# A change to a kernel

A Trainium2 kernel in raw Bass. Each change is traced through the code before it is run; then its result is given, and at the end why.

## The inputs

From the reference program:

~~~python
kernel_name = 'mk_decoder_preln_d1_seqx_r8_062bf8'
~~~

The reference program's inputs, by name, type and shape:

~~~text
x: float32 [32, 128, 128]
ctx_2048: float32 [32, 128, 256]
mask_BxS2_fk1: float32 [32, 128]
L0_attn_w_qs: float32 [128, 1024]
L0_attn_w_ks: float32 [128, 1024]
L0_attn_w_vs: float32 [128, 1024]
L0_attn_w_rel_pos_k: float32 [192, 1024]
L0_attn_rel_embed_bias: float32 [1, 8, 1, 128]
L0_attn_rel_pos_bias: float32 [1, 8, 1, 128]
L0_attn_w_out: float32 [1024, 128]
L0_attn_b_out: float32 [128]
L0_xattn_W_src: float32 [256, 256]
L0_xattn_b_src: float32 [256]
L0_xattn_W_tgt: float32 [128, 128]
L0_xattn_b_tgt: float32 [128]
L0_xattn_W_out: float32 [128, 256]
L0_xattn_b_out: float32 [128]
L0_ffn_Wqkv: float32 [6, 128, 3072]
L0_ffn_q_scale: float32 [6, 64]
L0_ffn_k_scale: float32 [6, 64]
L0_ffn_Wo: float32 [6, 1024, 128]
L0_ffn_ln_g: float32 [6, 128]
L0_ffn_ln_b: float32 [6, 128]
L0_ffn_W1: float32 [6, 128, 682]
L0_ffn_b1: float32 [6, 682]
L0_ffn_W2: float32 [6, 341, 128]
L0_ffn_b2: float32 [6, 128]
~~~

## The kernel

This version passes the check below. Parts that the changes do not touch are left out, as marked.

~~~python
import math
import numpy as np
import concourse.bass as bass
import concourse.mybir as mybir
from concourse.alu_op_type import AluOpType as ALU
from contextlib import ExitStack
F32 = mybir.dt.float32
BF16 = mybir.dt.bfloat16
F32R = mybir.dt.float32r
ACT = mybir.ActivationFunctionType
X_AXIS = mybir.AxisListType.X
B, T, D = 32, 128, 128
H0, DK = 8, 128
NF = 192
NR = 2 * T - 1
CTX = 256
HX, DX = 8, 16
LAYERS, HL, DL = 6, 16, 64
WINDOW = 32
INNER = HL * DL
FF = int(D * 4 * 2 / 3)
G = 4
UNITS = B * HL // G
QUAD = 4
QUADS = B // QUAD
NQ = QUAD * T
FF_CHUNKS = [(0, 128), (128, 128), (256, FF - 256)]
OUT_CHUNKS = INNER // 128
EPS = 1e-5
MASKED = -1e30
SCORE_SCALE0 = DK ** -0.5
SCORE_SCALEX = DX ** -0.5
QK_SCALE = 8.0
# ... lines 34 to 57 left out
    half = np.arange(0, DL, 2, dtype=f)
    inv_freq = f(1.0) / f(10000.0) ** (half / f(DL))
    t = np.arange(T, dtype=f)
    freqs = t[:, None] * inv_freq[None, :]
    freqs = np.concatenate([freqs, freqs], -1)
    base = (half + f(0.4 * DL)) / f(1.4 * DL)
    power = (t - f(T // 2)) / f(WINDOW // 2)
    scale = base[None, :] ** power[:, None]
    scale = np.concatenate([scale, scale], -1)
    cos, sin = np.cos(freqs), np.sin(freqs)
    sign = np.concatenate([np.ones(DL // 2, f), -np.ones(DL // 2, f)])[None, :]
    q = f(QK_SCALE) * scale
    k = f(1.0) / scale
    return np.ascontiguousarray(np.stack([cos * q, cos * k, sin * q * sign, sin * k * sign], 1).astype(f))
def band_mask():
    i, j = np.arange(T)[:, None], np.arange(T)[None, :]
    return np.where((j <= i) & (j >= i - WINDOW), 0.0, MASKED).astype(np.float32)
def head_rows():
    return (np.arange(D)[:, None] // DX == np.arange(HX)[None, :]).astype(np.float32)
CONSTANTS = {
    "pos_feats": positional_features, "rotary": rotary_tables, "band": band_mask, "head_rows": head_rows,
    "eye": lambda: np.eye(128, dtype=np.float32),
}
def pipeline(eng, units, period, max_skew, emit, peeled=1, peeled_last=0, done=0, beside=None):
    bodies = units // period
    for i in range(peeled):
        for k in range(max(0, done - i * period), period):
            emit(k, i, lambda d, i=i, k=k: 0 <= i * period + k - d < units)
    with eng.Fori(peeled, bodies - peeled_last) as i:
        for k in range(period):
            emit(k, i, lambda d: True)
    for i in range(bodies - peeled_last, bodies):
        for k in range(period):
            emit(k, i, lambda d, i=i, k=k: i * period + k - d < units)
    for k in range(max_skew):
        emit(k, bodies, lambda d, k=k: k - d < 0)
        if beside:
            beside(k)
def reused(first, k, d, depth):
    return not (isinstance(first, int) and first + k - d < depth)
def build(nc, x, ctx_in, mask, w_qs, w_ks, w_vs, w_rel, emb_bias, pos_bias, w_out0, b_out0,
# ... lines 99 to 102 left out
    with ctx:
        def sb(name, shape, dt=F32):
            return ctx.enter_context(nc.sbuf_tensor(name, shape, dt))
        def pb(name):
            return ctx.enter_context(nc.psum_tensor(name, [128, 512], F32))
        def sem(name):
            return ctx.enter_context(nc.semaphore(name))
# ... lines 110 to 128 left out
        bank_pair = ctx.enter_context(nc.psum_tensor("bank_pair", [128, 2, 512], F32))
        banks += [bank_pair[:, 0, :], bank_pair[:, 1, :]]
        pos_scratch = nc.dram_tensor("pos_scratch", [2, T * H0 * NR + NR], F32, kind="Internal").ap()
# ... lines 132 to 142 left out
        def wait_apart(eng, semaphore, value):
            eng.wait_ge(semaphore, value)
            eng.sem_inc(passed[id(eng)], 1)
        part1 = ExitStack()
        def sb1(name, shape, dt=F32):
            return part1.enter_context(nc.sbuf_tensor(name, shape, dt))
        A_w = sb1("A_w", [128, H0, 128])
        C_w = (sb1("C_hi", [128, H0, NR], F32R), sb1("C_lo", [128, H0, NR], F32R))
        M_w = (sb1("M_hi", [128, H0, 128], F32R), sb1("M_lo", [128, H0, 128], F32R))
        u_b = sb1("u_b", [128, H0])
        pos_c = sb1("pos_c", [128, H0, NR])
        srcT = sb1("srcT", [128, 2, 2 * D])
        tgtT = sb1("tgtT", [128, D])
        outxT = sb1("outxT", [128, 2, D])
        btgt = sb1("btgt", [128, 1])
        bk = sb1("bk", [128, 1])
        bv_row = sb1("bv_row", [128, D])
        bo0_row = sb1("bo0_row", [128, D])
        box_row = sb1("box_row", [128, D])
        heads = sb1("heads", [128, HX])
        mrow = sb1("mrow", [128, B, T])
        mcol = sb1("mcol", [128, B])
        setup = ExitStack()
        def sbs(name, shape, dt=F32):
            return setup.enter_context(nc.sbuf_tensor(name, shape, dt))
        wq_raw = sbs("wq_raw", [128, H0 * DK])
        wk_raw = sbs("wk_raw", [128, H0 * DK])
        wv_raw = sbs("wv_raw", [128, H0 * DK])
        wo_raw = sbs("wo_raw", [128, H0, D])
        rel_a = sbs("rel_a", [128, H0 * DK])
        rel_b = sbs("rel_b", [NF - 128, H0 * DK])
        feat_a = sbs("feat_a", [128, NR])
        feat_b = sbs("feat_b", [NF - 128, NR])
        eb = sbs("eb", [128, H0])
        pbias = sbs("pbias", [128, H0])
        src_raw = sbs("src_raw", [128, 2, CTX])
        tgt_raw = sbs("tgt_raw", [128, D])
        outx_raw = sbs("outx_raw", [128, 2 * D])
# ... lines 181 to 193 left out
        REST_LOADS = [
# ... lines 195 to 205 left out
        def setup_order(prepare, products):
            prepare(0)
            for h in range(H0):
                if h + 1 < H0:
                    prepare(h + 1)
                products(h)
        def setup_tensor(pe):
            n = [0]
            def group(results):
                if n[0] >= 4:
                    pe.wait_ge(setup_ev, n[0] - 3)
                for out_ap, lhsT, rhs, start, stop, tr in results(banks[n[0] % 4]):
                    last = nc.tensor.matmul(out_ap, lhsT, rhs, start=start, stop=stop, is_transpose=tr)
                last.then_inc(setup_pe, 1)
                n[0] += 1
            def prepare(h):
                group(lambda bank: [(bank[:, 128 * j:128 * j + 128], w[:, h * DK:(h + 1) * DK], ident[:, :], True, True, True)
                                    for j, w in enumerate((wq_raw, wk_raw, wv_raw))])
                group(lambda bank: [(bank[:, 0:NR], rel_a[:, h * DK:(h + 1) * DK], feat_a[:, :], True, False, None),
                                    (bank[:, 0:NR], rel_b[:, h * DK:(h + 1) * DK], feat_b[:, :], False, True, None)])
            def products(h):
                pe.wait_ge(setup_ev, 4 * h if h else 2)
                pe.wait_ge(setup_cp, h + 1)
                w = wT[:, h % 2]
                group(lambda bank: [(bank[:, 0:128], w[:, 0, :], w[:, 1, :], True, True, None),
                                    (bank[:, 128:256], w[:, 2, :], wo_raw[:, h, :], True, True, None),
                                    (bank[:, 256:257], w[:, 1, :], eb[:, h:h + 1], True, True, None)])
                group(lambda bank: [(bank[:, 0:NR], w[:, 0, :], relT[:, h % 2, :], True, True, None),
                                    (bank[:, 256:256 + NR], pb_rep[:, h % 2, :], relT[:, h % 2, :], True, True, None)])
# ... lines 235 to 244 left out
        def setup_vector(dve):
            n = [0]
            def take(copies):
                dve.wait_ge(setup_pe, n[0] + 1)
                copies(banks[n[0] % 4]).then_inc(setup_ev, 1)
                n[0] += 1
            def prepare(h):
                take(lambda bank: nc.vector.tensor_copy(wT[:, h % 2], bank[:, 0:384].rearrange("p (j n) -> p j n", j=3)))
                take(lambda bank: nc.vector.tensor_copy(relT[:, h % 2, :], bank[:, 0:NR]))
                nc.vector.tensor_copy(pb_rep[:, h % 2, :], pbias[:, h:h + 1].to_broadcast([128, 128])).then_inc(setup_cp, 1)
            def products(h):
                def first(bank):
                    nc.vector.tensor_scalar(A_w[:, h, :], bank[:, 0:128], SCORE_SCALE0, None, ALU.mult)
                    nc.vector.tensor_copy(u_b[:, h:h + 1], bank[:, 256:257])
                    nc.vector.tensor_copy(M_w[0][:, h, :], bank[:, 128:256]).then_inc(setup_hi, 1)
                    dve.wait_ge(setup_hi, 2 * h + 1)
                    return nc.vector.tensor_tensor(M_w[1][:, h, :], bank[:, 128:256], M_w[0][:, h, :].bitcast(F32), ALU.subtract)
                def second(bank):
                    nc.vector.tensor_scalar(C_w[0][:, h, :], bank[:, 0:NR], SCORE_SCALE0, None, ALU.mult).then_inc(setup_hi, 1)
                    nc.vector.tensor_copy(pos_c[:, h, :], bank[:, 256:256 + NR])
                    dve.wait_ge(setup_hi, 2 * h + 2)
                    return nc.vector.scalar_tensor_tensor(C_w[1][:, h, :], bank[:, 0:NR], SCORE_SCALE0, C_w[0][:, h, :].bitcast(F32),
                                                          ALU.mult, ALU.subtract)
                take(first)
                take(second)
            def last(bank):
                nc.vector.tensor_copy(tgtT[:, :], bank[:, 0:128])
                nc.vector.tensor_copy(outxT[:, :, :], bank[:, 128:384].rearrange("p (c n) -> p c n", c=2))
                return nc.vector.tensor_copy(mcol[:, :], bank[:, 384:384 + B])
# ... lines 274 to 278 left out
            dve.wait_ge(loaded_rest, 16 * len(REST_LOADS))
            nc.vector.tensor_copy(band_bf[:, :, :], band_f[:, :].unsqueeze(1).to_broadcast([128, 2, T])).then_inc(const_cast, 1)
        SETUP_RESULTS = 4 * H0 + 2
        setup.close()
# ... lines 283 to 293 left out
        xhT_hi = sb1("xhT_hi", [128, 2, T], F32R)
        xhT_lo = sb1("xhT_lo", [128, 2, T], F32R)
        GT = sb1("GT", [128, 2, H0, T])
        pos_sb = sb1("pos_sb", [128, H0, NR])
        sc = sb1("sc", [128, 2, H0, T])
        Y = sb1("Y", [128, 2, H0, D])
        pT = sb1("pT", [128, H0, T])
        nmax = sb1("nmax", [128, 2, H0])
        rsum = sb1("rsum", [128, 2, H0])
        rinv = sb1("rinv", [128, 2, H0])
        xb = sb1("xb", [128, 2, D])
        x1 = sb1("x1", [128, 2, D])
        x1b = sb1("x1b", [128, 2, D])
        xh2 = sb1("xh2", [128, 2, D])
        xh2T = sb1("xh2T", [128, 2, T])
        ctx_sb = sb1("ctx_sb", [128, 2, CTX])
        ctxT = sb1("ctxT", [128, 2, T])
        kT = sb1("kT", [128, T])
        kexp = sb1("kexp", [128, HX, T])
        v2 = sb1("v2", [128, 2, HX, DX + 1])
        q2T = sb1("q2T", [128, T])
        madd = sb1("madd", [128, T])
        p2 = sb1("p2", [128, 2, HX, T])
        p2T = sb1("p2T", [128, HX, T])
        nmax2 = sb1("nmax2", [128, 2, HX])
        r2 = sb1("r2", [128, HX])
        upd = sb1("upd", [128, D])
        updT = sb1("updT", [128, T])
        zh = sb1("zh", [128, D])
        S1 = {n: sem("a_" + n) for n in (
            "stats1 mean1 shift1 rstd1 xh xhT_mm xhT_hi xhT xhT_lo G_mm G pos_mm pos pos_stored shifted_in S_mm summed nmax exp psum rinv pn "
            "pT_mm pT Y_mm Y o_mm xb x1 x1b stats2 mean2 shift2 rstd2 xh2 xh2T_mm xh2T ctx_in ctxT_mm ctxT K_mm KV_mm kv kT v2b v2 kexp q2_mm max2 q2T "
            "madd S2_mm summed2 nmax2 exp2 p2T_mm p2T o2_mm r2 upd updT_mm updT out2_mm x2 stats3 mean3 shift3 rstd3 zh zT_mm zT").split()}
        YB = [banks[0], banks[1]]
        W0 = [banks[2], banks[3]]
        POS_PS = W0 + YB
        W1b = [banks[4], banks[5]]
        SMALL_T = banks[6][:, 0:128]
        CTX_T = banks[6][:, 128:384]
        KQ_PS = banks[6][:, 384:512]
        V_PS = banks[7][:, 0:128]
        O_PS = banks[7][:, 128:256]
        O2_PS = banks[0][:, 0:HX * (DX + 1)]
        HALF = H0 // 2
# ... lines 338 to 355 left out
        def shifted_view(slot):
            v = pos_scratch[slot, T - 1:T]
            return bass.AP(v.tensor, v.offset, [[H0 * NR - 1, T], [NR, H0], [1, T]])
        def split_product(out_ap, lhsT, rhs):
            nc.tensor.matmul(out_ap, lhsT[1], rhs[0], start=True, stop=False)
            nc.tensor.matmul(out_ap, lhsT[0], rhs[1], start=False, stop=False)
            return nc.tensor.matmul(out_ap, lhsT[0], rhs[0], start=False, stop=True)
        def part1_tensor(pe):
            def emit(k, i, on):
# ... lines 365 to 367 left out
                if on(0):
                    pe.wait_ge(S1["xh"], u0 + 1)
                    if reused(first, k, 0, 2):
                        pe.wait_ge(S1["q2T"], u0 - 1)
                    elif reused(first, k, 0, 1):
                        pe.wait_ge(S1["xhT"], u0)
                    nc.tensor.transpose(SMALL_T, xh[:, i0, :], ident[:, :]).then_inc(S1["xhT_mm"], 1)
                if on(1):
# ... lines 376 to 378 left out
                    else:
                        pe.wait_ge(S1["q2T"], u1)
                    for c in range(2):
                        last = nc.tensor.transpose(CTX_T[:, c * 128:c * 128 + 128], ctx_sb[:, i1, c * 128:c * 128 + 128], ident[:, :])
# ... lines 383 to 397 left out
                if on(3):
# ... lines 399 to 401 left out
                    elif on(2):
                        pe.wait_ge(S1["q2T"], u1)
                    else:
                        pe.wait_ge(S1["updT"], u2)
                    nc.tensor.transpose(SMALL_T, zh[:, :], ident[:, :]).then_inc(S1["zT_mm"], 1)
                if on(0):
                    for h in range(H0):
                        if h % HALF == 0:
                            pe.wait_ge(S1["pos"], 4 * u0 + 1 + h // HALF)
                        last = nc.tensor.matmul(W0[h // HALF][:, h % HALF * 128:h % HALF * 128 + 128], A_w[:, h, :], xhT[:, i0, :], start=True, stop=True)
                    last.then_inc(S1["G_mm"], 1)
# ... lines 413 to 478 left out
                    pe.wait_ge(S1["kv"], u1 + 1)
                    if on(2):
                        pe.wait_ge(S1["updT"], u2 + 1)
                    nc.tensor.transpose(SMALL_T, xh2[:, i1, :], ident[:, :]).then_inc(S1["xh2T_mm"], 1)
                if on(2):
                    pe.wait_ge(S1["updT"], u2 + 1)
                    if on(1):
                        pe.wait_ge(S1["x1"], u1 + 1)
                    else:
                        pe.wait_ge(S1["x2"], u2)
                    nc.tensor.matmul(O_PS, xh2T[:, i2, :], outxT[:, 0, :], start=True, stop=False)
                    nc.tensor.matmul(O_PS, updT[:, :], outxT[:, 1, :], start=False, stop=True).then_inc(S1["out2_mm"], 1)
                if on(1):
                    pe.wait_ge(S1["xh2T"], u1 + 1)
                    nc.tensor.matmul(KQ_PS, tgtT[:, :], xh2T[:, i1, :], start=True, stop=True).then_inc(S1["q2_mm"], 1)
                    pe.wait_ge(S1["q2T"], u1 + 1)
                    pe.wait_ge(S1["kexp"], u1 + 1)
                    pe.wait_ge(S1["pT"], u1 + 1)
                    for j in range(2):
                        last = nc.tensor.matmul(W1b[j][:, :], q2T[:, :], kexp[:, HALF * j:HALF * (j + 1), :].rearrange("p h n -> p (h n)"), start=True, stop=True)
                    last.then_inc(S1["S2_mm"], 1)
            pipeline(pe, B, 2, 3, emit, peeled=2)
        def part1_scalar(act):
            def emit(k, i, on):
                first = 2 * i
                u0, u1, u2, u3 = first + k, first + k - 1, first + k - 2, first + k - 3
                i0, i1, i2 = k % 2, (k - 1) % 2, k % 2
                if on(0):
                    act.wait_ge(S1["xhT_mm"], u0 + 1)
                    if reused(first, k, 0, 2):
                        act.wait_ge(S1["Y_mm"], u0 - 1)
                    nc.scalar.activation(xhT_hi[:, i0, :], SMALL_T, ACT.Copy).then_inc(S1["xhT_hi"], 1)
                    nc.scalar.activation(xhT[:, i0, :], SMALL_T, ACT.Copy).then_inc(S1["xhT"], 1)
                if on(1):
                    act.wait_ge(S1["ctxT_mm"], u1 + 1)
                    if reused(first, k, 1, 1):
                        act.wait_ge(S1["KV_mm"], u1)
                    nc.scalar.activation(ctxT[:, :, :].rearrange("p c n -> p (c n)"), CTX_T, ACT.Copy).then_inc(S1["ctxT"], 1)
# ... lines 517 to 562 left out
        def part1_vector(dve):
            def batch(u):
                return bass.ds(u, 1)
            def norm_stats(src, st, mv, which, u):
                nc.vector.bn_stats(st, src).then_inc(S1["stats" + which], 1)
                wait_apart(dve, S1["stats" + which], u + 1)
                nc.vector.bn_aggr(mv, st).then_inc(S1["mean" + which], 1)
            def first_norm(u, j, again):
                xin = x_all[:, batch(u), :].rearrange("p a n -> p (a n)")
                norm_stats(xin, st1[:, j, :], mv1[:, j, :], "1", u)
                dve.wait_ge(S1["rstd1"], u + 1)
                if again:
                    dve.wait_ge(S1["xhT_mm"], u - 1)
                nc.vector.tensor_scalar(xh[:, j, :], xin, mv1[:, j, 0:1], rs1[:, j, :], ALU.subtract, ALU.mult).then_inc(S1["xh"], 1)
            def emit(k, i, on):
                first = 2 * i
                u0, u1, u2 = first + k, first + k - 1, first + k - 2
                i0, i1, i2 = k % 2, (k - 1) % 2, k % 2
                def pos_pair(pr):
                    dve.wait_ge(S1["pos_mm"], 4 * u0 + pr + 1)
                    nc.vector.tensor_tensor(pos_sb[:, 2 * pr:2 * pr + 2, :].rearrange("p h n -> p (h n)"), POS_PS[pr][:, 0:2 * NR],
                                            pos_c[:, 2 * pr:2 * pr + 2, :].rearrange("p h n -> p (h n)"), ALU.add).then_inc(S1["pos"], 1)
                def sum_scores(j):
                    part = sc[:, i0, HALF * j:HALF * (j + 1), :].rearrange("p h n -> p (h n)")
                    return nc.vector.tensor_tensor(part, W0[j][:, :], part, ALU.add)
                if on(2):
                    dve.wait_ge(S1["S2_mm"], u2 + 1)
                    dve.wait_ge(S1["madd"], u2 + 1)
                    if reused(first, k, 2, 2):
                        dve.wait_ge(S1["p2T_mm"], u2 - 1)
                    for j in range(2):
                        last = nc.vector.tensor_tensor(p2[:, i2, HALF * j:HALF * (j + 1), :], W1b[j][:, :].rearrange("p (h n) -> p h n", h=HALF),
                                                       madd[:, :].unsqueeze(1).to_broadcast([128, HALF, T]), ALU.add)
                    last.then_inc(S1["summed2"], 1)
                    dve.wait_ge(S1["summed2"], u2 + 1)
                    nc.vector.tensor_reduce(r2max[:, :], p2[:, i2, :, :], X_AXIS, ALU.max, negate=True).then_inc(S1["max2"], 1)
                    dve.wait_ge(S1["max2"], u2 + 1)
                    if reused(first, k, 2, 2):
                        dve.wait_ge(S1["exp2"], u2 - 1)
                    nc.vector.tensor_scalar(nmax2[:, i2, :], r2max[:, :], SCORE_SCALEX, None, ALU.mult).then_inc(S1["nmax2"], 1)
                if on(0):
                    if reused(first, k, 0, 1):
                        dve.wait_ge(S1["pos_stored"], 16 * u0)
                    for pr in range(3):
                        pos_pair(pr)
                if on(1):
                    dve.wait_ge(S1["exp"], u1 + 1)
                    if reused(first, k, 1, 2):
                        dve.wait_ge(S1["pn"], u1 - 1)
                    nc.vector.reciprocal(rinv[:, i1, :], rsum[:, i1, :]).then_inc(S1["rinv"], 1)
                if on(0):
# ... lines 614 to 621 left out
                if on(1):
                    mr = mrow[:, batch(u1), :].rearrange("p a n -> p (a n)")
                    dve.wait_ge(S1["K_mm"], u1 + 1)
                    if reused(first, k, 1, 1):
                        dve.wait_ge(S1["kexp"], u1)
                    nc.vector.scalar_tensor_tensor(kT[:, :], KQ_PS, bk[:, :], mr, ALU.add, ALU.mult).then_inc(S1["kv"], 1)
                    if reused(first, k, 1, 2):
                        dve.wait_ge(S1["o2_mm"], u1 - 1)
                    vdst = v2[:, i1, :, 0:DX]
                    dve.wait_ge(S1["KV_mm"], u1 + 1)
                    nc.vector.tensor_tensor(vdst, V_PS.rearrange("p (h n) -> p h n", h=HX), bv_row[:, :].rearrange("p (h n) -> p h n", h=HX), ALU.add).then_inc(S1["v2b"], 1)
                    nc.vector.tensor_scalar(madd[:, :], mr, 0.0, MASKED, ALU.is_equal, ALU.mult).then_inc(S1["madd"], 1)
                    dve.wait_ge(S1["v2b"], u1 + 1)
                    nc.vector.tensor_scalar(vdst, vdst, mcol[:, batch(u1)], None, ALU.mult).then_inc(S1["v2"], 1)
                if on(-1):
                    first_norm(u0 + 1, (k + 1) % 2, reused(first, k, -1, 2))
                if on(2):
                    o2 = O2_PS.rearrange("p (h n) -> p h n", h=HX)
                    dve.wait_ge(S1["o2_mm"], u2 + 1)
                    nc.vector.reciprocal(r2[:, :], o2[:, :, DX]).then_inc(S1["r2"], 1)
                    dve.wait_ge(S1["r2"], u2 + 1)
                    if reused(first, k, 2, 1):
                        dve.wait_ge(S1["updT_mm"], u2)
                    nc.vector.tensor_tensor(upd[:, :].rearrange("p (h n) -> p h n", h=HX), o2[:, :, 0:DX],
                                            r2[:, :].unsqueeze(2).to_broadcast([128, HX, DX]), ALU.mult).then_inc(S1["upd"], 1)
                if on(1):
                    dve.wait_ge(S1["o_mm"], u1 + 1)
                    dve.wait_ge(S1["xb"], u1 + 1)
                    if reused(first, k, 1, 2):
                        dve.wait_ge(S1["x1b"], u1 - 1)
                    nc.vector.tensor_tensor(x1[:, i1, :], O_PS, xb[:, i1, :], ALU.add).then_inc(S1["x1"], 1)
                    wait_apart(dve, S1["x1"], u1 + 1)
                    norm_stats(x1[:, i1, :], st2[:, i1, :], mv2[:, i1, :], "2", u1)
# ... lines 655 to 658 left out
                if on(1):
                    dve.wait_ge(S1["rstd2"], u1 + 1)
                    if reused(first, k, 1, 2):
                        dve.wait_ge(S1["xh2T_mm"], u1 - 1)
                    nc.vector.tensor_scalar(xh2[:, i1, :], x1[:, i1, :], mv2[:, i1, 0:1], rs2[:, i1, :], ALU.subtract, ALU.mult).then_inc(S1["xh2"], 1)
                if on(0):
                    sum_scores(1).then_inc(S1["summed"], 1)
                if on(1):
                    dve.wait_ge(S1["q2_mm"], u1 + 1)
                    if reused(first, k, 1, 1):
                        dve.wait_ge(S1["S2_mm"], u1)
                    nc.vector.scalar_tensor_tensor(q2T[:, :], KQ_PS, btgt[:, :], mr, ALU.add, ALU.mult).then_inc(S1["q2T"], 1)
                if on(2):
                    dve.wait_ge(S1["out2_mm"], u2 + 1)
                    dve.wait_ge(S1["x1b"], u2 + 1)
                    xout = x_all[:, batch(u2), :].rearrange("p a n -> p (a n)")
                    nc.vector.tensor_tensor(xout, O_PS, x1b[:, i2, :], ALU.add).then_inc(S1["x2"], 1)
                    wait_apart(dve, S1["x2"], u2 + 1)
                    norm_stats(xout, st3[:, i2, :], mv3[:, i2, :], "3", u2)
# ... lines 678 to 680 left out
                if on(2):
                    dve.wait_ge(S1["rstd3"], u2 + 1)
                    if reused(first, k, 2, 1):
                        dve.wait_ge(S1["zT_mm"], u2)
                    nc.vector.tensor_scalar(zh[:, :], xout, mv3[:, i2, 0:1], rs3[:, i2, :], ALU.subtract, ALU.mult).then_inc(S1["zh"], 1)
            first_norm(0, 0, False)
            pipeline(dve, B, 2, 2, emit, peeled=2, peeled_last=1)
        r2max = sb1("r2max", [128, HX])
        def part1_pool(pool):
            def rstd(mv, rs, which, u):
                wait_apart(pool, S1["mean" + which], u + 1)
                nc.gpsimd.tensor_scalar(rs, mv[:, 1:2], EPS, 0.0, ALU.add, ALU.add).then_inc(S1["shift" + which], 1)
                pool.wait_ge(S1["shift" + which], u + 1)
                nc.gpsimd.tensor_tensor(rs, rs, neg_half[:, 0:1], ALU.pow).then_inc(S1["rstd" + which], 1)
            def first_norm(u, j):
                rstd(mv1[:, j, :], rs1[:, j, :], "1", u)
            def emit(k, i, on):
                first = 2 * i
                u0, u1, u2 = first + k, first + k - 1, first + k - 2
                i1, i2 = (k - 1) % 2, k % 2
                if on(0):
                    pool.wait_ge(S1["xhT"], u0 + 1)
                    if reused(first, k, 0, 2):
                        pool.wait_ge(S1["Y_mm"], u0 - 1)
                    nc.gpsimd.tensor_tensor(xhT_lo[:, k % 2, :], xhT[:, k % 2, :], xhT_hi[:, k % 2, :].bitcast(F32), ALU.subtract).then_inc(S1["xhT_lo"], 1)
                if on(1):
                    pool.wait_ge(S1["rinv"], u1 + 1)
                    nc.gpsimd.tensor_tensor(sc[:, i1, :, :], sc[:, i1, :, :], rinv[:, i1, :].unsqueeze(2).to_broadcast([128, H0, T]), ALU.mult).then_inc(S1["pn"], 1)
                    nc.gpsimd.tensor_tensor(xb[:, i1, :], x_all[:, bass.ds(u1, 1), :].rearrange("p a n -> p (a n)"), bo0_row[:, :], ALU.add).then_inc(S1["xb"], 1)
                    pool.wait_ge(S1["kv"], u1 + 1)
                    if reused(first, k, 1, 1):
                        pool.wait_ge(S1["S2_mm"], u1)
                    nc.gpsimd.tensor_tensor(kexp[:, :, :], kT[:, :].unsqueeze(1).to_broadcast([128, HX, T]),
                                            heads[:, :].unsqueeze(2).to_broadcast([128, HX, T]), ALU.mult).then_inc(S1["kexp"], 1)
                if on(-1):
                    first_norm(u0 + 1, (k + 1) % 2)
                if isinstance(first, int) and first + k < 4:
                    if first + k == 0:
                        wait_apart(pool, L["w_attn"], 16 * ATTN_LOADS)
                    split_wqkv(pool, 0, 2 * (first + k))
                    split_wqkv(pool, 0, 2 * (first + k) + 1)
                if on(1):
                    rstd(mv2[:, i1, :], rs2[:, i1, :], "2", u1)
                    nc.gpsimd.tensor_tensor(x1b[:, i1, :], x1[:, i1, :], box_row[:, :], ALU.add).then_inc(S1["x1b"], 1)
                if on(2):
                    rstd(mv3[:, i2, :], rs3[:, i2, :], "3", u2)
            first_norm(0, 0)
            pipeline(pool, B, 2, 2, emit, peeled=2, peeled_last=1)
        part1.close()
        w1_raw = sb("w1_raw", [128, 2 * FF])
        w1_hi = sb("w1_hi", [128, 2 * FF], F32R)
        w1_lo = sb("w1_lo", [128, 2 * FF], F32R)
# ... lines 733 to 768 left out
        L = {n: sem("l_" + n) for n in (
# ... lines 770 to 772 left out
        O = {n: sem("o_" + n) for n in "copied T_mm added stored_even stored_odd".split()}
        O_stored = [O["stored_even"], O["stored_odd"]]
        zeroed = sem("zeroed")
        ATTN_LOADS, FFN_LOADS = 4, 10
# ... lines 777 to 780 left out
        UB = HL // G
        def layer_loads(sp):
            def load_attention(l):
                if not isinstance(l, int):
                    wait_apart(sp, L["proj"], l * UNITS)
                    wait_apart(sp, L["rot0"], l * UNITS)
                    wait_apart(sp, L["tab"], l)
                    wait_apart(sp, L["WO"], l * B)
                lay = bass.ds(l, 1)
                sp.dma_start(wqkv_raw, Wqkv[lay].rearrange("a p n -> p (a n)")).then_inc(L["w_attn"], 16)
                sp.dma_start(wo[:, :, :], Wo[lay].rearrange("a (c p) n -> p (a c) n", p=128)).then_inc(L["w_attn"], 16)
                sp.dma_start(qk_scl[:, 0, :], q_scale[lay].rearrange("a n -> (a n)").partition_broadcast(128)).then_inc(L["w_attn"], 16)
                sp.dma_start(qk_scl[:, 1, :], k_scale[lay].rearrange("a n -> (a n)").partition_broadcast(128)).then_inc(L["w_attn"], 16)
            def load_ffn(l):
                lay = bass.ds(l, 1)
                if not isinstance(l, int):
                    wait_apart(sp, Fm["res"], l * QUADS)
                sp.dma_start(w1_raw[:, :], W1[lay].rearrange("a p n -> p (a n)")).then_inc(L["w_ffn"], 16)
                sp.dma_start(w2[:, 0:2, :], W2[lay, 0:256].rearrange("a (c p) n -> p (a c) n", p=128)).then_inc(L["w_ffn"], 16)
                sp.dma_start(w2[0:FF - 256, 2, :], W2[lay, 256:FF].rearrange("a p n -> p (a n)")).then_inc(L["w_ffn"], 16)
                for j, v in enumerate((ln_g, ln_b, b2)):
                    sp.dma_start(vecs[:, j:j + 1], v[lay].rearrange("a p -> p a")).then_inc(L["w_ffn"], 16)
                for half in range(2):
                    sp.dma_start(b1c[:, half, 0:2], b1[lay, half * FF:half * FF + 256].rearrange("a (c p) -> p (a c)", p=128)).then_inc(L["w_ffn"], 16)
                    sp.dma_start(b1c[0:FF - 256, half, 2:3], b1[lay, half * FF + 256:(half + 1) * FF].rearrange("a p -> p a")).then_inc(L["w_ffn"], 16)
            return load_attention, load_ffn
        def attention_tensor(pe, l, beside):
            U, NB = l * UNITS, l * B
            def emit(k, i, on):
                first = 8 * i
                def n(d):
                    return U + first + (k - d)
# ... lines 813 to 881 left out
        def batch_of(i, k, d):
            return 2 * i + (k - d) // UB
        def attention_scalar(act, l, beside):
            U = l * UNITS
            def emit(k, i, on):
                first = 8 * i
                def n(d):
                    return U + first + (k - d)
# ... lines 890 to 916 left out
        def shift_copy(dst, src, width):
            nc.vector.tensor_copy(dst[0:64], src[0:64])
            return nc.vector.tensor_copy(dst[64:128, :, 1:T], src[64:128, :, 0:T - 1])
        def attention_vector(dve, l, beside):
            U, NB = l * UNITS, l * B
            def shifted_batch(b, j):
                z = zT[:, bass.ds(b, 1), :].rearrange("p a n -> p (a n)")
                hi, lo = (x[:, j, :] for x in xs)
                nc.vector.tensor_copy(hi[0:64, :], z[0:64, :])
                nc.vector.tensor_copy(hi[64:128, 1:T], z[64:128, 0:T - 1]).then_inc(L["xs_hi"], 1)
                dve.wait_ge(L["xs_hi"], NB + b + 1)
                nc.vector.tensor_tensor(lo[0:64, :], z[0:64, :], hi[0:64, :].bitcast(F32), ALU.subtract)
                nc.vector.tensor_tensor(lo[64:128, 1:T], z[64:128, 0:T - 1], hi[64:128, 1:T].bitcast(F32), ALU.subtract).then_inc(L["xs"], 1)
            def emit(k, i, on):
                first = 8 * i
                def n(d):
                    return U + first + (k - d)
                if on(1):
# ... lines 935 to 941 left out
                    nc.vector.tensor_tensor(crossed[:, j4, :, :].rearrange("p (a h) n -> p a h n", a=2), qk,
                                            rot_tab[:, 2:4, :].unsqueeze(2).to_broadcast([128, 2, G, DL]), ALU.mult).then_inc(L["own_crossed"], 1)
                    if reused(first, k, 1, 2):
                        dve.wait_ge(L["clamp"], n(1) - 1)
                    nc.vector.tensor_reduce(ss[:, j, :], sq[:, j, :, :], X_AXIS, ALU.add).then_inc(L["ssum"], 1)
                if on(4):
                    j = (k - 4) % 2
# ... lines 949 to 953 left out
                    nc.vector.tensor_tensor(nm[:, j, :, :], mx[:, j, :, :].rearrange("p o h -> p h o"),
                                            rn[:, (k - 4) % 8, 0:G].rearrange("p (h o) -> p h o", o=2), ALU.mult).then_inc(L["nm"], 1)
                if on(5):
                    dve.wait_ge(L["T2"], n(5) + 1)
# ... lines 958 to 960 left out
                if on(6):
# ... lines 962 to 966 left out
                    if reused(first, k, 6, 2):
                        dve.wait_ge(L["OT"], n(6) - 1)
                    nc.vector.tensor_tensor(o_sb[:, j, :, :], pv[:, :, 0:DL], ri[:, j, :].unsqueeze(2).to_broadcast([128, G, DL]), ALU.mult).then_inc(L["o"], 1)
                if on(8) and (k - 8) % UB == UB - 1:
                    b = batch_of(i, k, 8)
                    dve.wait_ge(L["WO"], NB + b + 1)
                    zb = zT[:, bass.ds(b, 1), :].rearrange("p a n -> p (a n)")
                    nc.vector.tensor_tensor(zb, y_ps, zb, ALU.add).then_inc(L["res"], 1)
                if on(-2) and (k + 2) % UB == 0:
                    if reused(first, k, -2, 2 * UB):
# ... lines 977 to 985 left out
        def attention_pool(pool, l):
            U = l * UNITS
            def emit(k, i, on):
                first = 8 * i
                def n(d):
                    return U + first + (k - d)
                j, j4 = k % 2, k % 4
                wait_apart(pool, L["ssum"], n(0) + 1)
                nc.gpsimd.tensor_scalar(ssc[:, j, :], ss[:, j, :], 1e-24, 0.0, ALU.max, ALU.add).then_inc(L["clamp"], 1)
                pool.wait_ge(L["clamp"], n(0) + 1)
                if reused(first, k, 0, 8):
                    pool.wait_ge(L["exp"], n(0) - 7)
                nc.gpsimd.tensor_tensor(rn[:, k % 8, :], ssc[:, j, :], neg_half[:, 0:2 * G], ALU.pow).then_inc(L["rn"], 1)
                pool.wait_ge(L["own_crossed"], n(0) + 1)
                if reused(first, k, 0, 4):
                    pool.wait_ge(L["T1"], n(0) - 3)
                hl = DL // 2
                nc.gpsimd.tensor_tensor(rot[:, j4, :, 0:hl], own[:, j4, :, 0:hl], crossed[:, j4, :, hl:DL], ALU.add)
                nc.gpsimd.tensor_tensor(rot[:, j4, :, hl:DL], own[:, j4, :, hl:DL], crossed[:, j4, :, 0:hl], ALU.add).then_inc(L["rot0"], 1)
                pool.wait_ge(L["rn"], n(0) + 1)
                pool.wait_ge(L["rot0"], n(0) + 1)
                nc.gpsimd.tensor_tensor(rot[:, j4, G:2 * G, :], rot[:, j4, G:2 * G, :],
                                        rn[:, k % 8, G:2 * G].unsqueeze(2).to_broadcast([128, G, DL]), ALU.mult).then_inc(L["rot"], 1)
            pipeline(pool, UNITS, 8, 0, emit)
        mean_ps, var_ps, yf_ps = banks[0], banks[1], banks[7]
        def ffn_tensor(pe, l):
            Q = l * QUADS
            def emit(k, i, on):
                first = 2 * i
                def n(d):
                    return Q + first + (k - d)
                def gate_value(c):
                    turn = 3 * n(3) + c
                    g_ps, a_ps = gate_banks(c, k - 3)
                    c0, m = FF_CHUNKS[c]
                    if not (isinstance(first, int) and 3 * (first + k - 3) + c < 2):
                        pe.wait_ge(Fm["u"], turn - 1)
                    xq = [x[:, (k - 3) % 2, :] for x in xn]
                    split_product(g_ps[0:m, :], [w[:, FF + c0:FF + c0 + m] for w in w1], xq)
                    split_product(a_ps[0:m, :], [w[:, c0:c0 + m] for w in w1], xq).then_inc(Fm["ga"], 1)
# ... lines 1026 to 1044 left out
            def mean(first, k):
                pe.wait_ge(Fm["xs4"], Q + first + k + 1)
                if reused(first, k, 0, 1):
                    pe.wait_ge(Fm["xc"], Q + first + k)
                nc.tensor.matmul(mean_ps[:, :], mean_w[:, :], xs4[:, k % 2, :, :].rearrange("p a n -> p (a n)"), start=True, stop=True).then_inc(Fm["mean_mm"], 1)
            def variance(first, k):
                pe.wait_ge(Fm["sq"], Q + first + k + 1)
                if reused(first, k, 0, 1):
                    pe.wait_ge(Fm["xn0"], Q + first + k)
                for a in range(QUAD):
                    last = nc.tensor.matmul(var_ps[:, a:a + 1], xsq[:, k % 2, a * T:(a + 1) * T], mean_w[:, 0:1], start=True, stop=True)
                last.then_inc(Fm["var_mm"], 1)
            def spread_roots(first, k):
                pe.wait_ge(Fm["rstd_rep"], Q + first + k + 1)
                for a in range(QUAD):
                    last = nc.tensor.transpose(var_ps[:, a * T:(a + 1) * T], rstd_rep[:, a, :], ident[:, :])
                last.then_inc(Fm["rstd_mm"], 1)
# ... lines 1062 to 1075 left out
            def rest():
                pe.wait_ge(L["w_ffn"], 16 * FFN_LOADS * (l + 1))
                pe.wait_ge(L["w1_split"], l + 1)
                pipeline(pe, QUADS, 2, 4, emit, peeled=2, done=3)
            return beside, rest
        def gate_banks(c, k):
            t = (3 * (k % 2) + c) % 2
            return banks[2 + 2 * t], banks[3 + 2 * t]
        def ffn_scalar(act, l):
            Q = l * QUADS
            def emit(k, i, on):
                first = 2 * i
                def n(d):
                    return Q + first + (k - d)
# ... lines 1090 to 1100 left out
            def squares(first, k):
                act.wait_ge(Fm["xc"], Q + first + k + 1)
                if reused(first, k, 0, 2):
                    act.wait_ge(Fm["var_mm"], Q + first + k - 1)
                nc.scalar.activation(xsq[:, k % 2, :], xc[:, k % 2, :], ACT.Square).then_inc(Fm["sq"], 1)
            def beside(k):
                if k in (2, 3):
                    squares(0, k - 2)
                if k == 7:
                    squares(2, 0)
            def rest():
                act.wait_ge(L["w_ffn"], 16 * FFN_LOADS * (l + 1))
                pipeline(act, QUADS, 2, 4, emit, peeled=2, done=3)
            return beside, rest
        def ffn_vector(dve, l):
            Q = l * QUADS
            def emit(k, i, on):
                first = 2 * i
                def n(d):
                    return Q + first + (k - d)
# ... lines 1121 to 1132 left out
                if on(4):
                    dve.wait_ge(Fm["y_mm"], n(4) + 1)
                    zb = zT[:, bass.ds((first + (k - 4)) * QUAD, QUAD), :].rearrange("p a n -> p (a n)")
                    nc.vector.scalar_tensor_tensor(zb, yf_ps[:, :], vecs[:, 2:3], zb, ALU.add, ALU.add).then_inc(Fm["res"], 1)
                if on(3):
                    value_chunk(k - 3, n, 1)
                    value_chunk(k - 3, n, 2)
            def centre(first, k):
                dve.wait_ge(Fm["mean_mm"], Q + first + k + 1)
                dve.wait_ge(Fm["xs4"], Q + first + k + 1)
                nc.vector.tensor_tensor(xc[:, k % 2, :], xs4[:, k % 2, :, :].rearrange("p a n -> p (a n)"), mean_ps[:, :], ALU.subtract).then_inc(Fm["xc"], 1)
            def shift_variance(first, k):
                dve.wait_ge(Fm["var_mm"], Q + first + k + 1)
                nc.vector.tensor_scalar(var_sb[:, :], var_ps[:, 0:QUAD], EPS, None, ALU.add).then_inc(Fm["var"], 1)
            def repeat_roots(first, k):
                dve.wait_ge(Fm["rstd"], Q + first + k + 1)
                nc.vector.tensor_copy(rstd_rep[:, :, :], var_sb[:, :].unsqueeze(2).to_broadcast([128, QUAD, T])).then_inc(Fm["rstd_rep"], 1)
            def norm(first, k):
                done = Q + first + k + 1
                dve.wait_ge(Fm["rstd_mm"], done)
                nc.vector.tensor_tensor(xn0[:, :], xc[:, k % 2, :], var_ps[:, :], ALU.mult).then_inc(Fm["xn0"], 1)
                dve.wait_ge(Fm["xn0"], done)
                nc.vector.tensor_scalar(xn_f[:, :], xn0[:, :], vecs[:, 0:1], vecs[:, 1:2], ALU.mult, ALU.add).then_inc(Fm["xn_f"], 1)
                dve.wait_ge(Fm["xn_f"], done)
                nc.vector.tensor_copy(xn_hi[:, k % 2, :], xn_f[:, :]).then_inc(Fm["xn_hi"], 1)
                dve.wait_ge(Fm["xn_hi"], done)
                nc.vector.tensor_tensor(xn_lo[:, k % 2, :], xn_f[:, :], xn_hi[:, k % 2, :].bitcast(F32), ALU.subtract).then_inc(Fm["xn"], 1)
            def shifted_quad(q, j):
                shift_copy(xs4[:, j, :, :], zT[:, bass.ds(q * QUAD, QUAD), :], NQ).then_inc(Fm["xs4"], 1)
            def value_chunk(k, n, c):
                c0, m = FF_CHUNKS[c]
                t = (3 * (k % 2) + c) % 2
                _, a_ps = gate_banks(c, k)
                dve.wait_ge(Fm["gelu"], 3 * n(3) + c + 1)
                nc.vector.scalar_tensor_tensor(uf[0:m, k % 2, c, :], a_ps[0:m, :], b1c[0:m, 0, c:c + 1], gel[0:m, t, :],
                                               ALU.add, ALU.mult).then_inc(Fm["u"], 1)
            def beside(k):
                if k == 0:
# ... lines 1171 to 1191 left out
            def rest():
                dve.wait_ge(L["res"], (l + 1) * B)
                pipeline(dve, QUADS, 2, 4, emit, peeled=2, peeled_last=1, done=3)
                dve.wait_ge(Fm["res"], (l + 1) * QUADS)
            return beside, rest
        WQ = 3 * INNER // QUADS
        def split_wqkv(pool, l, e):
            cols = bass.ds(e * WQ, WQ)
            raw = wqkv_raw[:, cols]
            hi, lo = (w[:, :, :].rearrange("p a n -> p (a n)")[:, cols] for w in wqkv)
            nc.gpsimd.tensor_copy(hi, raw).then_inc(L["wqkv_hi"], 1)
            pool.wait_ge(L["wqkv_hi"], l * QUADS + e + 1)
            nc.gpsimd.tensor_tensor(lo, raw, hi.bitcast(F32), ALU.subtract).then_inc(L["wqkv_split"], 1)
        def ffn_pool(pool, l, has_next):
            Q = l * QUADS
            wait_apart(pool, L["w_ffn"], 16 * FFN_LOADS * (l + 1))
            nc.gpsimd.tensor_copy(w1_hi[:, :], w1_raw[:, :]).then_inc(L["w1_hi"], 1)
            pool.wait_ge(L["w1_hi"], l + 1)
            nc.gpsimd.tensor_tensor(w1_lo[:, :], w1_raw[:, :], w1_hi[:, :].bitcast(F32), ALU.subtract).then_inc(L["w1_split"], 1)
            def emit(k, i, on):
                first = 2 * i
                if on(0):
                    pool.wait_ge(Fm["var"], Q + first + k + 1)
                    nc.gpsimd.tensor_tensor(var_sb[:, :], var_sb[:, :], neg_half[:, 0:QUAD], ALU.pow).then_inc(Fm["rstd"], 1)
                if has_next and on(3):
                    if not reused(first, k, 3, 1):
                        wait_apart(pool, L["w_attn"], 16 * ATTN_LOADS * (l + 2))
                    split_wqkv(pool, l + 1, first + k - 3)
            pipeline(pool, QUADS, 2, 3, emit, peeled=2)
        def final_scalar(act):
            def emit(k, i, on):
                first = 2 * i
                if reused(first, k, 0, 2):
                    act.wait_ge(O["T_mm"], first + k - 1)
                nc.scalar.activation(zq[:, k % 2, :], zT[:, bass.ds((first + k) * QUAD, QUAD), :].rearrange("p a n -> p (a n)"), ACT.Copy).then_inc(O["copied"], 1)
            act.wait_ge(Fm["res"], LAYERS * QUADS)
            pipeline(act, QUADS, 2, 0, emit, peeled=2)
        def final_tensor(pe):
            def emit(k, i, on):
                first = 2 * i
                pe.wait_ge(O["copied"], first + k + 1)
                if reused(first, k, 0, 2):
                    pe.wait_ge(O["added"], first + k - 1)
                for a in range(QUAD):
                    last = nc.tensor.transpose(banks[k % 2][:, a * 128:(a + 1) * 128], zq[:, k % 2, a * 128:(a + 1) * 128], ident[:, :])
                last.then_inc(O["T_mm"], 1)
            pipeline(pe, QUADS, 2, 0, emit, peeled=2)
        def final_vector(dve):
            def emit(k, i, on):
                first = 2 * i
                dve.wait_ge(O["T_mm"], first + k + 1)
                if reused(first, k, 0, 2):
                    dve.wait_ge(O_stored[k % 2], 16 * i)
                nc.vector.tensor_tensor(res[:, k % 2, :, :].rearrange("p a n -> p (a n)"), banks[k % 2][:, :],
                                        x_all[:, bass.ds((first + k) * QUAD, QUAD), :].rearrange("p a n -> p (a n)"), ALU.add).then_inc(O["added"], 1)
            pipeline(dve, QUADS, 2, 0, emit, peeled=2)
        def final_sync(sp):
            def emit(k, i, on):
                first = 2 * i
                wait_apart(sp, O["added"], first + k + 1)
                sp.dma_start(out[bass.ds((first + k) * QUAD, QUAD)].rearrange("b t d -> t b d"), res[:, k % 2, :, :]).then_inc(O_stored[k % 2], 16)
            pipeline(sp, QUADS, 2, 0, emit, peeled=2)
            for stored in O_stored:
                sp.wait_ge(stored, 16 * QUADS // 2)
# ... lines 1256 to 1279 left out
        def _(pe):
            setup_tensor(pe)
            pe.wait_ge(setup_ev, SETUP_RESULTS)
            part1_tensor(pe)
            pe.wait_ge(S1["zT"], B)
            nc.tensor.nop().then_inc(part1_done, 1)
            pe.wait_ge(const_cast, 2)
            with pe.Fori(0, LAYERS) as l:
                ffn_start, ffn_rest = ffn_tensor(pe, l)
                attention_tensor(pe, l, ffn_start)
                ffn_rest()
            final_tensor(pe)
# ... lines 1292 to 1317 left out
        def _(act):
            act.wait_ge(setup_ev, SETUP_RESULTS)
            part1_scalar(act)
            act.wait_ge(S1["zT"], B)
            nc.scalar.nop().then_inc(part1_done, 1)
            act.wait_ge(part1_done, 4)
            with act.Fori(0, LAYERS) as l:
                ffn_start, ffn_rest = ffn_scalar(act, l)
                attention_scalar(act, l, ffn_start)
                ffn_rest()
            final_scalar(act)
# ... lines 1329 to 1343 left out
_INS = ["x", "ctx_2048", "mask_BxS2_fk1", "L0_attn_w_qs", "L0_attn_w_ks", "L0_attn_w_vs", "L0_attn_w_rel_pos_k",
# ... lines 1345 to 1348 left out
def kernel(**inputs):
# ... lines 1350 to 1354 left out
    for name, a in given:
        arrays[f"in_{name}"] = a
        args.append(nc.dram_tensor(f"in_{name}", a.shape, mybir.dt.from_np(a.dtype), kind="ExternalInput").ap())
    args.append(nc.dram_tensor("out_0", (B, T, D), F32, kind="ExternalOutput").ap())
# ... lines 1359 to 1362 left out
~~~

## The check

Each version is built for the chip and then run in the instruction-level simulator with its race detector on. The run must end, and the outputs must be finite and agree with the reference within bounds. A version can fail by a data race, a semaphore race, a deadlock, NaN or inf, wrong values, a read of memory that it has not written, or a refusal by the build. The simulator fills memory that was never written with NaN and refuses most reads of bytes that still belong to an earlier tile.

## Change 1, to the kernel above

~~~diff
--- before.py
+++ after.py
@@ -73,7 +73,7 @@
     i, j = np.arange(T)[:, None], np.arange(T)[None, :]
     return np.where((j <= i) & (j >= i - WINDOW), 0.0, MASKED).astype(np.float32)
 def head_rows():
-    return (np.arange(D)[:, None] // DX == np.arange(HX)[None, :]).astype(np.float32)
+    return (np.arange(D)[:, None] // DX % (HX // 2) == np.arange(HX // 2)[None, :]).astype(np.float32)
 CONSTANTS = {
     "pos_feats": positional_features, "rotary": rotary_tables, "band": band_mask, "head_rows": head_rows,
     "eye": lambda: np.eye(128, dtype=np.float32),
@@ -159,7 +159,7 @@
         bv_row = sb1("bv_row", [128, D])
         bo0_row = sb1("bo0_row", [128, D])
         box_row = sb1("box_row", [128, D])
-        heads = sb1("heads", [128, HX])
+        heads = sb1("heads", [128, HX // 2])
         mrow = sb1("mrow", [128, B, T])
         mcol = sb1("mcol", [128, B])
         setup = ExitStack()
@@ -309,7 +309,7 @@
         ctx_sb = sb1("ctx_sb", [128, 2, CTX])
         ctxT = sb1("ctxT", [128, 2, T])
         kT = sb1("kT", [128, T])
-        kexp = sb1("kexp", [128, HX, T])
+        kexp = sb1("kexp", [128, HX // 2, T])
         v2 = sb1("v2", [128, 2, HX, DX + 1])
         q2T = sb1("q2T", [128, T])
         madd = sb1("madd", [128, T])
@@ -495,7 +495,8 @@
                     pe.wait_ge(S1["kexp"], u1 + 1)
                     pe.wait_ge(S1["pT"], u1 + 1)
                     for j in range(2):
-                        last = nc.tensor.matmul(W1b[j][:, :], q2T[:, :], kexp[:, HALF * j:HALF * (j + 1), :].rearrange("p h n -> p (h n)"), start=True, stop=True)
+                        rows = slice(HALF * DX * j, HALF * DX * (j + 1))
+                        last = nc.tensor.matmul(W1b[j][:, :], q2T[rows, :], kexp[rows, :, :].rearrange("p h n -> p (h n)"), start=True, stop=True)
                     last.then_inc(S1["S2_mm"], 1)
             pipeline(pe, B, 2, 3, emit, peeled=2)
         def part1_scalar(act):
@@ -710,8 +711,8 @@
                     pool.wait_ge(S1["kv"], u1 + 1)
                     if reused(first, k, 1, 1):
                         pool.wait_ge(S1["S2_mm"], u1)
-                    nc.gpsimd.tensor_tensor(kexp[:, :, :], kT[:, :].unsqueeze(1).to_broadcast([128, HX, T]),
-                                            heads[:, :].unsqueeze(2).to_broadcast([128, HX, T]), ALU.mult).then_inc(S1["kexp"], 1)
+                    nc.gpsimd.tensor_tensor(kexp[:, :, :], kT[:, :].unsqueeze(1).to_broadcast([128, HALF, T]),
+                                            heads[:, :].unsqueeze(2).to_broadcast([128, HALF, T]), ALU.mult).then_inc(S1["kexp"], 1)
                 if on(-1):
                     first_norm(u0 + 1, (k + 1) % 2)
                 if isinstance(first, int) and first + k < 4:
~~~

### Trace

1. The diff, hunk by hunk.
 - `head_rows()` returns `[128, 4]`: entry (p, h) is 1 where `p // 16 % 4 == h`. It was `[128, 8]`.
 - `heads` in SBUF goes from `[128, 8]` to `[128, 4]`.
 - `kexp` in SBUF goes from `[128, 8, 128]` to `[128, 4, 128]`, so 4096 bytes per partition become 2048.
 - The S2 matmuls on PE take `rows` of `q2T` and `kexp`, 64 partitions each, into `W1b[0]` and `W1b[1]` (banks 4 and 5).
 - The Pool multiply that builds `kexp` broadcasts to `HALF` instead of `HX`.
 - No semaphore, wait or increment changes.

2. The constant. `//` and `%` have equal precedence and associate to the left, and `==` binds last. The expression is therefore `((p // 16) % 4) == h`, with shapes (128, 1) against (1, 4), giving (128, 4). For p = 0..15 the column is 0, for p = 48..63 it is 3, for p = 64..79 it is 0 again, and for p = 112..127 it is 3. Every row has exactly one 1. The DMA into `heads` and the loop over `CONSTANTS` are in left-out lines (the load list and `kernel`). Source and destination are both `[128, 4]` now, so a whole-tensor copy agrees, but the line itself is unseen.

3. Arithmetic of the products. Before, head g had S2[q, g, n] = sum over p with p // 16 == g of q2T[p, q] * kT[p, n], with zeros for all other rows.
 - j = 0: `rows = slice(0, 64)`. Column block h of `kexp` is nonzero on rows 16h..16h+15 within 0..63, which gives head h, for 0..3.
 - j = 1: `rows = slice(64, 128)`. Block h is nonzero on rows 64+16h..64+16h+15, which have p // 16 = 4 + h, so head 4 + h.
 Would rows of the other half leak in, since block h now holds two heads? The row slice removes them. `W1b[j]` block h therefore holds head 4j + h, as before.

4. The consumer. `p2[:, i2, HALF * j:HALF * (j + 1), :]` is read from `W1b[j][:, :].rearrange("p (h n) -> p h n", h=HALF)`, so head 4j + h lands in slot 4j + h. That agrees with step 3. Dropped terms were exact zeros, so the sums agree up to rounding.

5. Shapes and names. `HALF = H0 // 2` = 4 and is set in `build` before `part1_tensor` and `part1_pool`, so both closures see it. `HX // 2` = 4 equals it. `HALF * DX` = 64. `kexp[rows, :, :].rearrange("p h n -> p (h n)")` is [64, 512]; `q2T[rows, :]` is [64, 128]; the output is [128, 512] fp32, 2048 bytes, exactly one bank. On Pool, `kT[:, :].unsqueeze(1).to_broadcast([128, 4, 128])` and `heads[:, :].unsqueeze(2).to_broadcast([128, 4, 128])` match `kexp[:, :, :]`. All three are in SBUF, legal for Pool.

6. Legality of an operand starting at partition 64. Is a K = 64 product on rows 64..127 accepted? The Trainium skill's TensorE page takes the row tile from where the stationary and moving operands start in SBUF, at 0, 32, 64 or 96. Both operands start at 64 together here, and the output starts at partition 0 with all 128 columns. K = 64 is already in the kernel: `rel_b` has `NF - 128` = 64 partitions in the setup product, though at base 0. The two starts agree, so nothing printed speaks for a refusal.

7. PSUM between row tiles. The two matmuls now sit in different row groups and may overlap in time. Do they write one bank? The skill's PSUM page makes different row tiles of one tiling mode in one bank and quadrant a collision. `W1b = [banks[4], banks[5]]`, so j = 0 writes bank 4 and j = 1 writes bank 5. Two banks, no collision. `start=True` on each clears the written bits of its own bank only. The product before them, into `KQ_PS`, is in bank 6 and uses all 128 rows.

8. Completion. Only j = 1 carries `last.then_inc(S1["S2_mm"], 1)`. With concurrent row tiles, could the increment fire while j = 0 is still writing bank 4? The TensorE page states that matmuls start and end in program order, also when packed into tiles, and that a single increment on the last is sound. So `dve.wait_ge(S1["S2_mm"], u2 + 1)` covers both banks.

9. Reuse of `kexp` and `q2T`, by hand.
 - u1 = 0: Pool waits `kv` >= 1 and writes `kexp` with no reuse wait (`reused(first, k, 1, 1)` is false at first + k - 1 = 0). PE waits `q2T` >= 1, `kexp` >= 1, `pT` >= 1, then both matmuls, making `S2_mm` 1.
 - u1 = 1: Pool waits `S2_mm` >= 1, then overwrites. DVE likewise waits `S2_mm` >= 1 before `q2T`.
 - u1 = 17: waits on `S2_mm` >= 17, after both readers of batch 16.
 - u1 = 31: `kexp` reaches 32 and PE waits for 32.
 The counts are untouched. By step 8, `S2_mm` also means that both reads have ended.

10. Unwritten reads. The Pool write fills all 128 partitions and all four blocks. PE reads rows 0..63 and 64..127 over all four blocks, exactly those bytes. `q2T` is written over all 128 partitions by DVE's `scalar_tensor_tensor`.

11. Addresses. Buffers after `kexp` in `part1` move down by about 2 KiB. Does that expose a new overlap with the closed `setup` tensors? Those share the region at the front of the second `sb1` group. `xhT_hi` to `pT` already take about 40 KiB (`GT`, `sc` and `Y` 8192 each, `pos_sb` 8160, `pT` 4096, two 1024s). The printed `setup` tensors sum to about 31 KiB, with some lines of that group left out, so the moved buffers appear to lie beyond that region. PE and ACT wait `setup_ev` >= `SETUP_RESULTS` before part 1. Overlap with later tensors after `part1.close()` goes through `part1_done`; the exact lines on the sync queue are left out and are not guessed at. The space used only shrinks.

12. Other readers. The printed code names `kexp` as a buffer only in the Pool write and the S2 matmuls, and `heads` only in the Pool multiply. Left-out parts of `emit` cannot be checked.

13. Weighing. No fault is found in the printed lines. The riskiest new access is the j = 1 matmul on row tile 64 running beside j = 0; it is closed by `W1b = [banks[4], banks[5]]` and the program-order completion of matmuls. What remains is the builder's treatment of a base-64 fp32 operand and the unseen load of `heads`. The forecast is a pass.

Verdict before the run: it passes the check (chance of passing: 86 in 100).

### Result

The version passed the check. It also gave the right result on a Trainium2 chip.

## Why change 1 passed

A near version failed with a data race:

~~~text
PsumBankConflict: PSUM bank conflict (core 0): PE WRITE(bank4) and the earlier PE WRITE(bank4) both use PSUM bank 4, partitions 0-31, and nothing orders them: the earlier instruction is PE instruction #183 and engine PE is only synchronized with PE instructions through #182. PSUM collision: two Tensor Engine matmuls from different row tiles (stationary operands at SBUF partitions 0 and 64, tiling mode 32x128) write the same PSUM bank quadrant (partitions 0-127 and 0-127) without ordering. The PE array runs different row tiles of one tiling mode concurrently; on trn2 this is NRT error 1004 (PSUM_COLLISION) at 4 or more fp32 columns per matmul and silently wrong sums at 1-2 columns.
[cut]
~~~

From that version to this one (the hunks that bear on the fault; 5 others are left out):

~~~diff
--- before.py
+++ after.py
@@ -495,7 +495,7 @@
                     pe.wait_ge(S1["kexp"], u1 + 1)
                     pe.wait_ge(S1["pT"], u1 + 1)
-                    for g in range(HX // 2):
-                        rows = slice(2 * DX * g, 2 * DX * (g + 1))
-                        last = nc.tensor.matmul(W1b[g % 2][:, g // 2 * 256:(g // 2 + 1) * 256], q2T[rows, :], kexp[rows, :, :].rearrange("p h n -> p (h n)"), start=True, stop=True)
+                    for j in range(2):
+                        rows = slice(HALF * DX * j, HALF * DX * (j + 1))
+                        last = nc.tensor.matmul(W1b[j][:, :], q2T[rows, :], kexp[rows, :, :].rearrange("p h n -> p (h n)"), start=True, stop=True)
                     last.then_inc(S1["S2_mm"], 1)
             pipeline(pe, B, 2, 3, emit, peeled=2)
~~~

The risky place is the pair of S2 products, now on two row tiles. `rows = slice(HALF * DX * j, HALF * DX * (j + 1))` starts the stationary `q2T[rows, :]` at partitions 0 and 64, and the two matmuls have no wait between them. What keeps them apart is the output `W1b[j][:, :]`: `W1b = [banks[4], banks[5]]`, so each row tile has its own bank.

The near version had `for g in range(HX // 2)` with 32-row slices and wrote `W1b[g % 2]`. So g = 0 (rows from 0) and g = 2 (rows from 64) both wrote bank 4, in different column halves. The message names that: two PE writes to bank 4, stationary operands "at SBUF partitions 0 and 64, tiling mode 32x128", with nothing ordering them. Disjoint columns did not help.

The rule, in the message and on the skill's PSUM page: different row tiles of one tiling mode may not write one bank and quadrant without synchronisation.

Values hold because each row of `heads` has a single 1 in column `p // 16 % 4`, and the row slice leaves out the other half's four heads. Block h of bank 4 + j is head 4j + h, which `p2[:, i2, HALF * j:HALF * (j + 1), :]` expects. The chip run confirmed the result.

The trace in hindsight. Step 7 decided it: two row tiles, banks 4 and 5. Step 8 rightly rests the single increment on matmuls completing in program order, which the TensorE page states.

No step's conclusion is false, but both sums in step 11 are a little high: `xhT_hi` to `pT` come to 38880 bytes (about 38 KiB, not 40) and the printed `setup` tensors to 30264 bytes (about 29.6 KiB, not 31). Recounted: 64 rows per product, 512 output columns, 2048 bytes in a bank, and `kexp` from 4096 to 2048 bytes.

The result settles the doubts of steps 2 and 6: the load of the narrower `heads` agrees, and fp32 operands starting at partition 64 build and run. Steps 2, 11 and 12 rested partly on left-out lines: the load, some `setup` tensors and other readers. Step 11's "appear to lie beyond that region" stayed an estimate; the pass shows no fault there.

To carry over. When a full-height matmul is split by partition rows into row tiles, list the PSUM bank of every output: on trn2 different row tiles of one tiling mode that write one bank and quadrant need a synchronisation between them or separate banks, even for disjoint columns.
